# A change to a kernel

A Trainium2 kernel in raw Bass. Each change is traced through the code before it is run; then its result is given, and at the end why.

## The inputs

From the reference program:

~~~python
kernel_name = 'mk_conv_attn_hybrid_d2_conv_nchw128_r4_524494'
~~~

The reference program's inputs, by name, type and shape:

~~~text
x: float32 [8, 32, 16, 16]
L0_conv_w_off: float32 [18, 32, 3, 3]
L0_conv_b_off: float32 [18]
L0_conv_w_dcn: float32 [32, 32, 3, 3]
L1_attn_v_matrix: float32 [4, 8, 1, 32, 32]
L1_attn_q_matrix: float32 [4, 8, 1, 32, 32]
L1_ffn_gate_w: float32 [16, 32]
L1_ffn_gate_b: float32 [16]
L1_ffn_weight1: float32 [16, 33, 128]
L1_ffn_weight2: float32 [16, 129, 32]
~~~

## The kernel

This version passes the check below. Parts that the changes do not touch are left out, as marked.

~~~python
from contextlib import ExitStack
import numpy as np
import concourse.bass as bass
from concourse import mybir
F32 = mybir.dt.float32
ACT = mybir.ActivationFunctionType
ALU = mybir.AluOpType
AX = mybir.AxisListType
B, C, H, W = 8, 32, 16, 16
T = H * W
TAPS, KS = 9, 3
LAYERS, HEADS = 4, 8
E, HID, TOPK = 16, 128, 8
EPS = 1e-5
P = 128
GB = P // C
G = B // GB
PAIRS = GB // 2
HALVES = 2
HR = H // HALVES
PH = HR * W
CUTS = ((0, 6, 0), (6, 10, 4), (10, 16, 8))
WIN = 8
SLOT = WIN * WIN
NWIN = len(CUTS) ** 2
OC = 2 * TAPS
BO = GB * OC
# ... lines 28 to 34 left out
BANDS = len(CUTS)
MOST = (TAPS + 1) // 2
# ... lines 37 to 40 left out
    return next(first for a, b, first in CUTS if a <= v < b)
# ... lines 42 to 75 left out
def build(nc, ap):
# ... lines 77 to 79 left out
    with ExitStack() as ctx:
        def sb(name, shape):
            return ctx.enter_context(nc.sbuf_tensor(name, shape, F32))
        def sem(name):
            return ctx.enter_context(nc.semaphore(name))
        table = sb("table", [P, all_w])
        at = {}
        o = 0
        for n in list(FIRST) + [n for n in consts if n not in FIRST]:
            at[n] = table[:, o:o + consts[n].shape[1]]
            o += consts[n].shape[1]
# ... lines 91 to 98 stand in the diff
        gate_w = sb("gate_w", [P, G, P])
        gate_b = sb("gate_b", [E, T])
        w1 = sb("w1", [P, E // 4, HID])
        b1 = sb("b1", [E, HID])
        w2 = sb("w2", [P, E, C])
        b2 = sb("b2", [E, C])
        warm = sb("warm", [P, T])
        eps = sb("eps", [P, 1])
# ... lines 107 to 120 stand in the diff
        wts = [sb(f"wts{g}", [P, PAIRS, CHUNKS, T]) for g in range(G)]
        samp = [sb(f"samp{g}", [P, 2 * MOST, T]) for g in range(G)]
        far_pos = sb("far_pos", [P, HALVES, BO])
# ... lines 124 to 129 stand in the diff
        ln_s = sb("ln_s", [P, 2, 7, G, 2 * GB])
        z_t = [[sb(f"z_t{n}_{g}", [P, 2, P]) for g in range(G)] for n in range(2)]
        z = [[sb(f"z{n}_{g}", [P, T]) for g in range(G)] for n in range(2)]
# ... lines 133 to 148 left out
        pool_e = sb("pool_e", [P, E, B])
        hid_d = sb("hid_d", [P, 4, 4 * 5 * B])
        ex_d = sb("ex_d", [P, B, C])
# ... lines 152 to 161 stand in the diff
        logit_ps = [bank[0], bank[1]]
        route_ps = [bank[1], bank[5]]
        pool_ps = [bank[4], bank[7]]
        rep_ps = [bank[0], bank[1]]
# ... lines 166 to 187 stand in the diff
        @block.sync
        def _(sp):
# ... lines 190 to 196 stand in the diff
            sp.dma_start(v_d[:], ap["v_d"]).then_inc(s["vd_in"], 16)
            sp.dma_start(gate_w[:], ap["gate_w"]).then_inc(s["ffn_in"], 16)
            sp.dma_start(gate_b[:], ap["gate_b"]).then_inc(s["ffn_in"], 16)
            sp.dma_start(w1[:], ap["w1"]).then_inc(s["ffn_in"], 16)
            sp.dma_start(b1[:], ap["b1"]).then_inc(s["ffn_in"], 16)
            sp.dma_start(w2[:], ap["w2"]).then_inc(s["ffn_in"], 16)
            sp.dma_start(b2[:], ap["b2"]).then_inc(s["ffn_in"], 16)
            for g in range(G):
                sp.wait_ge(s["y_done"], g + 1)
                sp.dma_start(ap["out"][g], y[g][:]).then_inc(s["out_done"], 16)
            sp.wait_ge(s["out_done"], 16 * G)
        FFN_IN = 16 * 6
        @block.gpsimd
        def _(pool):
# ... lines 211 to 217 stand in the diff
            count = [0]
            def link(ins):
                count[0] += 1
                ins.then_inc(s["vector_op"], 1)
                dve.wait_ge(s["vector_op"], count[0])
# ... lines 223 to 235 left out
            def group_norm(g):
                dve.wait_ge(s["x0_in"] if g == 0 else s["x1_in"], 16)
                link(dve.bn_stats(gn_stats[:, g, :], x_in[g][:]))
                r = gn_r
                dve.bn_aggr(gn_mv[:, g, :], gn_stats[:, g, :]).then_inc(s["gn_var"], 1)
                dve.wait_ge(s["gn_var"], g + 1)
# ... lines 242 to 273 stand in the diff
            def product(g, u):
                r, h = UNITS[u]
                dve.wait_ge(s["hat_done"], 2 * g + h + 1)
                n = 2 * TAPS
                d = hat[g][h][:, r * n * 2 * WIN:(r + 1) * n * 2 * WIN].rearrange("p (s a) -> p s a", s=n)
                out = prod[g][u].rearrange("p (s m) -> p s m", s=n).rearrange("p s (y x) -> p s y x", x=WIN)
# ... lines 280 to 294 stand in the diff
                q = slice(CUTS[band][0] * W, CUTS[band][1] * W)
                m = q.stop - q.start
                dve.wait_ge(s["smp_mm"], n + 1)
                dve.tensor_copy(samp[g][:, 0:MOST, q],
# ... lines 299 to 308 stand in the diff
                dve.tensor_tensor(
                    far_hat.rearrange("p (n q) -> p n q", q=W),
                    far_pos[:].rearrange("p h c -> p (h c)").unsqueeze(2).broadcast_to([P, n, W]),
                    at["count_up"].unsqueeze(1).broadcast_to([P, n, W]), ALU.subtract).then_inc(s["far_dist"][g], 1)
                dve.wait_ge(s["far_abs"][g], 1)
                dve.tensor_scalar(far_hat, far_hat, 1.0, 1.0, ALU.min, ALU.subtract).then_inc(s["far_pos"][g], 1)
                dve.wait_ge(s["far_pos"][g], HALVES + 1)
                hats = far_hat.rearrange("p (h b n) -> p h b n", h=HALVES, b=GB)
                for h in range(HALVES):
                    for k in range(TAPS):
# ... lines 319 to 323 left out
                        dve.tensor_tensor(far_prod.rearrange("p b (y x) -> p b y x", x=W),
                                          hy.unsqueeze(3).broadcast_to([P, GB, H, W]),
                                          hx.unsqueeze(2).broadcast_to([P, GB, H, W]),
                                          ALU.mult).then_inc(s["far_prod"][g], 1)
                        dve.wait_ge(s["far_smp"][g], step_at + 1)
                        q = slice(h * PH, (h + 1) * PH)
                        for b in range(GB):
                            parity, m = slot_of(b, k)
                            rows = slice(b * C, (b + 1) * C)
                            dve.tensor_copy(samp[g][rows, parity * MOST + m, q],
# ... lines 334 to 340 stand in the diff
                dve.wait_ge(s["ln_sq"][g], n + 1)
                dve.tensor_reduce(st(1), seg(ln_sq[g][:]), AX.X, ALU.add).then_inc(s["ln_var"][g], 1)
            def ln_scale(n, g):
# ... lines 344 to 347 left out
                dve.tensor_tensor(seg(z_t[n][g][:].rearrange("p h q -> p (h q)")), seg(tok_ps[g][:, 0:T]),
                                  st(6).unsqueeze(2).broadcast_to([P, 2 * GB, C]), ALU.mult).then_inc(s["zt_done"][g], 1)
# ... lines 350 to 370 left out
            def experts():
# ... lines 372 to 395 left out
                for g in range(G):
                    b = slice(g * GB, (g + 1) * GB)
                    dve.tensor_tensor(ex_d[:, b], bank[7][:, 0:C].unsqueeze(1).broadcast_to([P, GB, C]),
                                      at["own_image"][:, b].unsqueeze(2).broadcast_to([P, GB, C]),
                                      ALU.mult).then_inc(s["ex_done"], 1)
                for g in range(G):
                    dve.wait_ge(s["y_mm"], g + 1)
# ... lines 403 to 443 stand in the diff
            chain_gram(0, 0)
            ln_variance(0, 1)
# ... lines 446 to 465 left out
            ln_variance(1, 1)
            ln_scale(1, 1)
# ... lines 468 to 476 stand in the diff
            act.dma_start(w_off[:], ap["w_off"]).then_inc(s["woff_in"], 16)
            act.wait_ge(s["eps_set"], 1)
            act.activation(prob[:, 0:1], eps[:, 0:1], ACT.Sqrt).then_inc(s["act_table"], 1)
# ... lines 480 to 493 stand in the diff
                for i, n in enumerate((4, 4, 1)):
                    act.wait_ge(s["win_mm"], 3 * g + i + 1)
                    act.copy(win_t[g][:, 4 * i:4 * i + n].rearrange("p w q -> p (w q)"),
                             win_ps[i][:, 0:n * P]).then_inc(s["win_done"], 1)
            def magnitude(g, h):
                act.wait_ge(s["dist"], 2 * g + h + 1)
                act.activation(hat[g][h][:], hat[g][h][:], ACT.Abs).then_inc(s["hat_abs"], 1)
            def evacuate(g, e):
                f = g * EVACS + e
                r, h, ms = BANKS[e]
                act.wait_ge(s["tr_bank"], f + 1)
                if len(ms) == 1:
                    act.copy(wts[g][:, :, LAST, h * PH:(h + 1) * PH],
                             ring[f % len(ring)][:, 0:PAIRS * P].rearrange("p (r q) -> p r q", r=PAIRS)
                             ).then_inc(s["evac"], 1)
                else:
                    act.copy(wts[g][:, r, ms[0]:ms[0] + 4, h * PH:(h + 1) * PH],
                             ring[f % len(ring)][:].rearrange("p (m q) -> p m q", m=4)).then_inc(s["evac"], 1)
            def sampled(g, band):
                n = BANDS * g + band
                q = slice(CUTS[band][0] * W, CUTS[band][1] * W)
                m = q.stop - q.start
                act.wait_ge(s["smp_mm"], n + 1)
# ... lines 517 to 522 stand in the diff
                act.activation(far_hat, far_hat, ACT.Abs).then_inc(s["far_abs"][g], 1)
                for n in range(HALVES * TAPS):
                    act.wait_ge(s["far_tr"][g], n + 1)
                    if n:
                        act.wait_ge(s["far_smp"][g], n)
                    for i in range(2):
                        act.copy(far_wts[:, 4 * i:4 * i + 4].rearrange("p w q -> p (w q)"),
                                 smp_ps[i][:]).then_inc(s["far_wts"][g], 1)
            def ln_square(n, g):
                act.wait_ge(s["ln_mm"][g], n + 1)
                act.activation(ln_sq[g][:], tok_ps[g][:, 0:T], ACT.Square).then_inc(s["ln_sq"][g], 1)
            def ln_root(n, g):
                act.wait_ge(s["ln_var"][g], n + 1)
                act.activation(ln_s[:, n, 3, g, :], ln_s[:, n, 1, g, :], ACT.Sqrt, bias=eps[:, 0:1],
                               scale=1.0 / C).then_inc(s["ln_std"][g], 1)
# ... lines 538 to 540 left out
            def chain_heads(l, g):
                act.wait_ge(s["qg_mm"][g], l + 1)
                act.copy(qg[g][:], tok_ps[g][:, 0:HEADS * C]).then_inc(s["qg_done"][g], 1)
            def chain_repeat(l, g):
                act.wait_ge(s["rep_mm"][g], l + 1)
                act.copy(gram_r[g][:], rep_ps[g][:, 0:P]).then_inc(s["rep_done"][g], 1)
            def chain_next(l, g):
                act.wait_ge(s["next_mm"][g], l + 1)
                act.copy(gram[g][:], chain_ps[g][:, 2 * P:3 * P]).then_inc(s["gram_done"][g], 1)
            def chain_move(l, g):
                act.wait_ge(s["move_mm"][g], l + 1)
# ... lines 552 to 574 stand in the diff
            evacuate(0, 9)
            sampled(0, 0)
            evacuate(1, 0)
            evacuate(1, 1)
            sampled(0, 1)
            evacuate(1, 2)
# ... lines 581 to 599 stand in the diff
            ln_square(0, 1)
            ln_root(0, 1)
# ... lines 602 to 634 left out
            for h in range(2):
                act.wait_ge(s["rt_mm"], h + 1)
                act.copy(route_t[:, h, :], route_ps[h][:, 0:P]).then_inc(s["rt_done"], 1)
            act.wait_ge(s["hid_mm"], 1)
            act.wait_ge(s["hid_set"], 1)
# ... lines 640 to 648 stand in the diff
            def keep_busy(n):
                pe.wait_ge(s["warm_set"], 1)
                for _ in range(n):
                    pe.matmul(warm_ps[:, 0:T], warm[:, 0:P], warm[:], start=True, stop=True)
# ... lines 653 to 678 stand in the diff
                    mm = pe.transpose(win_ps[w // 4][:, w % 4 * P:(w % 4 + 1) * P],
                                      gn_win[g][:, w:w + 2].rearrange("p w q -> p (w q)"), ident)
                    if w % 4 == 3 or w == NWIN - 1:
# ... lines 682 to 689 stand in the diff
                for e in [e for e in range(EVACS) if BANKS[e][:2] == (r, h)]:
# ... lines 691 to 698 stand in the diff
                        mm = pe.transpose(ring[f % len(ring)][:, i * P:(i + 1) * P],
                                          prod[g][unit_at(rr, h)][:, m * P:(m + 1) * P], ident)
                    mm.then_inc(s["tr_bank"], 1)
            def sample(g, band):
                n = BANDS * g + band
                pe.wait_ge(s["evac"], EVACS * g + (EVACS if band else EVACS // 2))
                if n == 0:
                    pe.wait_ge(s["win_done"], 6)
                    pe.wait_ge(s["psum_set"], 1)
                else:
                    pe.wait_ge(s["smp0_done"], n)
                if n > 1:
                    pe.wait_ge(s["smp1_done"], n - 1)
                y0, y1, _ = CUTS[band]
                for wx, (x0, x1_, _) in enumerate(CUTS):
                    win = BANDS * band + wx
                    for parity in range(2):
                        rows = slice(parity * SLOT, (parity + 1) * SLOT)
                        ps = smp_ps[(2 * n + parity) % 3][:, 0:MOST * (y1 - y0) * W].rearrange("p (j y x) -> p j y x", j=MOST, x=W)
                        for b in range(GB):
                            r, i = divmod(b, 2)
                            m0 = (TAPS * i + 1 - parity) // 2
                            m = MOST - (parity != i)
                            w = wts[g][rows, r, m0:m0 + m].rearrange("q m (y x) -> q m y x", x=W)
                            mm = pe.matmul(ps[b * C:(b + 1) * C, 0:m, :, x0:x1_],
                                           win_t[g][rows, (win - parity) % NWIN, b * C:(b + 1) * C],
# ... lines 725 to 746 stand in the diff
                    pe.wait_ge(s["far_prod"][g], n + 1)
                    if n:
                        pe.wait_ge(s["far_wts"][g], 2 * n)
                    for b in range(GB):
                        for w in range(2):
                            mm = pe.transpose(smp_ps[b // 2][:, (2 * b + w) % 4 * P:((2 * b + w) % 4 + 1) * P],
                                              far_prod[:, b, w * P:(w + 1) * P], ident)
                    mm.then_inc(s["far_tr"][g], 1)
                    pe.wait_ge(s["far_wts"][g], 2 * n + 2)
                    if n:
                        pe.wait_ge(s["far_done"][g], GB * n)
                    for b in range(GB):
                        for w in range(2):
                            mm = pe.matmul(smp_ps[2][b * C:(b + 1) * C, 0:P],
                                           far_win[:, w, b * C:(b + 1) * C], far_wts[:, 2 * b + w, :],
                                           start=(w == 0), stop=(w == 1), tile_position=(0, b * C),
                                           skip_group_check=True)
                    mm.then_inc(s["far_smp"][g], 1)
                pe.wait_ge(s["far_done"][g], GB * HALVES * TAPS)
            def center(n, g):
                src = (x1, x2)[n]
                if n == 0:
                    pe.wait_ge(s["x1_done"], g + 1)
                else:
                    pe.wait_ge(s["x2_done"][g], 1)
                for h in range(2):
                    mm = pe.matmul(tok_ps[g][:, h * P:(h + 1) * P], src[g][:, h * P:(h + 1) * P], at["center"],
                                   start=True, stop=True)
                mm.then_inc(s["ln_mm"][g], 1)
            def gram_start(g):
                pe.wait_ge(s["zt_done"][g], 1)
                for h in range(2):
                    mm = pe.matmul(tok_ps[g][:, 0:P], z_t[0][g][:, h, :], z_t[0][g][:, h, :], start=(h == 0), stop=(h == 1))
                mm.then_inc(s["gram_mm"][g], 1)
            def z_back(n, g):
                pe.wait_ge(s["zt_done"][g], n + 1)
                for h in range(2):
                    mm = pe.transpose((ch_ps, tok_ps)[n][g][:, h * P:(h + 1) * P], z_t[n][g][:, h, :], ident)
                mm.then_inc(s["z_tr"][g], 1)
# ... lines 786 to 788 left out
            def chain_part(l, g):
                pe.wait_ge(s["qg_done"][g], l + 1)
                pe.wait_ge(s["vd_in"], 16)
                for k in range(HEADS // 4):
                    for r in range(4):
                        h = 4 * k + r
                        mm = pe.matmul(chain_ps[g][r * C:(r + 1) * C, 0:P], qg[g][:, h * C:(h + 1) * C], v_d[:, l, h, :],
# ... lines 796 to 831 left out
            def experts():
# ... lines 833 to 840 left out
                pe.matmul(bank[6][:, 0:P], b1[:], at["expert_columns"][0:E, :], start=True, stop=False,
                          skip_group_check=True)
                for h in range(2):
                    pe.wait_ge(s["rt_done"], h + 1)
                    for g in range(G):
                        mm = pe.matmul(pool_ps[g][:, 0:GB * E], z_t[1][g][:, h, :],
# ... lines 847 to 856 left out
                for j in range(E // 4):
                    mm = pe.matmul(bank[6][:, 4 * B * j:4 * B * (j + 1)], w1[:, j, :],
# ... lines 859 to 861 left out
                pe.matmul(bank[7][:, 0:C], at["expert_columns"][0:E, :], b2[:], start=True, stop=False,
                          skip_group_check=True)
                pe.wait_ge(s["hid_done"], 1)
                for e in range(4):
                    for q in range(4):
                        mm = pe.matmul(bank[7][q * 4 * B:(q + 1) * 4 * B, 0:C], hid_d[:, q, e * 4 * B:(e + 1) * 4 * B],
                                       w2[:, 4 * q + e, :], start=False, stop=(e == 3),
                                       tile_position=(0, q * 4 * B), skip_group_check=True)
                mm.then_inc(s["ex_mm"], 1)
                fill(2, bank[0])
                for g in range(G):
                    pe.wait_ge(s["ex_done"], g + 1)
                    pe.wait_ge(s["x2_done"][g], 1)
                    pe.matmul(ch_ps[g][:, 0:T], ex_d[:, g * GB:(g + 1) * GB, :].rearrange("p b o -> p (b o)"), route[:],
# ... lines 876 to 887 stand in the diff
            transposes(0, 1, 1)
            sample(0, 0)
            transposes(1, 0, 0)
            sample(0, 1)
# ... lines 892 to 917 stand in the diff
            chain_gram(0, 0)
            chain_move(0, 0, 0)
# ... lines 920 to 961 left out
            center(1, 1)
            gate_start()
# ... lines 964 to 972 stand in the diff
    import concourse.bacc as bacc
    from concourse.bass_utils import run_bass_kernel_spmd
    f = np.float32
    consts = constants()
# ... lines 977 to 988 stand in the diff
    a["q_t"] = np.tile(q, (GB, 1, 1))
    v = np.asarray(L1_attn_v_matrix)[:, :, 0].transpose(3, 0, 1, 2)
# ... lines 991 to 1011 left out
~~~

## The check

Each version is built for the chip and then run in the instruction-level simulator with its race detector on. The run must end, and the outputs must be finite and agree with the reference within bounds. A version can fail by a data race, a semaphore race, a deadlock, NaN or inf, wrong values, a read of memory that it has not written, or a refusal by the build. The simulator fills memory that was never written with NaN and refuses most reads of bytes that still belong to an earlier tile.

## Change 1, to the kernel above

~~~diff
--- before.py
+++ after.py
@@ -91,8 +91,8 @@
         ident = at["identity"]
         same_image3 = at["same_image"].rearrange("p (b c) -> p b c", b=GB)
         x_in = [sb(f"x_in{g}", [P, T]) for g in range(G)]
-        w_off = sb("w_off", [P, TAPS, BO])
-        b_off = sb("b_off", [P, OC])
+        w_off = sb("w_off", [P, KS * C + 1])
+        b_off = w_off[:, KS * C:KS * C + 1]
         w_k = sb("w_k", [P, TAPS, C])
         q_t = sb("q_t", [P, LAYERS, HEADS * C])
         v_d = sb("v_d", [P, LAYERS, HEADS, P])
@@ -107,14 +107,14 @@
         gn_stats = sb("gn_stats", [P, G, 6])
         gn_mv = sb("gn_mv", [P, G, 2])
         gn_r = sb("gn_r", [P, G, 6])
-        gn_sh = [sb(f"gn_sh{g}", [P, KS, H + 2, W]) for g in range(G)]
+        gn_p = [sb(f"gn_p{g}", [P, H, W + 2]) for g in range(G)]
+        gn_a = [sb(f"gn_a{g}", [P, GB, H + 2, W]) for g in range(G)]
         gn_win = [sb(f"gn_win{g}", [P, NWIN + 1, SLOT]) for g in range(G)]
-        near_base = sb("near_base", [P, HALVES, OC * WIN])
         win_t = [sb(f"win_t{g}", [P, NWIN, P]) for g in range(G)]
-        off = [sb(f"off{g}", [P, HALVES, BO]) for g in range(G)]
-        near_max = sb("near_max", [P, G])
-        near_ok = sb("near_ok", [P, G])
-        is_far = ctx.enter_context(nc.sbuf_tensor("is_far", [1, G], mybir.dt.int32))
+        off_t = sb("off_t", [P, G, T])
+        near_max = sb("near_max", [P, 1])
+        near_ok = sb("near_ok", [P, 1])
+        is_far = ctx.enter_context(nc.sbuf_tensor("is_far", [1, 1], mybir.dt.int32))
         hat = [[sb(f"hat{g}_{h}", [P, BO * WIN]) for h in range(HALVES)] for g in range(G)]
         prods = [sb(f"prod{g}", [P, len(UNITS), UNIT]) for g in range(G)]
         prod = [[prods[g][:, u] for u in range(len(UNITS))] for g in range(G)]
@@ -124,6 +124,7 @@
         far_hat = prods[0][:, 0:2].rearrange("p u n -> p (u n)")
         far_prod = prod[0][2][:, 0:GB * T].rearrange("p (b n) -> p b n", b=GB)
         far_wts = prod[0][3][:, 0:GB * T].rearrange("p (w n) -> p w n", n=P)
+        far_src = [prod[0][2 + w][:, GB * T:GB * T + P] for w in range(2)]
         far_win = sb("far_win", [P, 2, P])
         x1 = [sb(f"x1_{g}", [P, T]) for g in range(G)]
         ln_sq = [sb(f"ln_sq{g}", [P, T]) for g in range(G)]
@@ -152,10 +153,14 @@
         y = [sb(f"y{g}", [P, T]) for g in range(G)]
         bank = [ctx.enter_context(nc.psum_tensor(f"bank{i}", [P, 512], F32)) for i in range(8)]
         ring = [bank[i] for i in RING]
-        off_ps = [[bank[0], bank[1]], [bank[6], bank[7]]]
-        win_ps = [bank[3], bank[4], bank[5]]
+        rpl_ps = [[bank[b][:, 0:T] for b in range(GB)],
+                  [bank[b][:, 0:T] for b in range(GB - 1)] + [bank[7][:, T:2 * T]]]
+        offc_ps = bank[7][:, 0:T]
+        off_ps = [bank[6][:, 0:T], bank[6][:, T:2 * T]]
+        count_ps = bank[6][0:1, 2 * T - 1:2 * T]
+        win_ps = [bank[4], bank[5], bank[3]]
         smp_ps = [bank[3], bank[4], bank[5]]
-        conv_ps = bank[6]
+        conv_ps = [bank[6], bank[2]]
         tok_ps = [bank[7], bank[6]]
         chain_ps = [bank[5], bank[4]]
         ch_ps = [bank[3], bank[2]]
@@ -166,22 +171,21 @@
         warm_ps = bank[7]
         s = {n: sem(n) for n in (
             "x0_in", "x1_in", "tab0_in", "tab1_in", "woff_in", "wk_in", "qv_in", "vd_in", "ffn_in",
-            "warm_set", "hid_set", "eps_set", "pad_set", "gn_var", "gn_std", "pad_done", "left_done", "right_done", "wins_done",
-            "base_set", "off_mm",
-            "off_read", "win_mm", "win_done", "dist", "hat_abs", "hat_done", "near_ok", "near_mm", "near_done", "prod",
+            "warm_set", "hid_set", "eps_set", "pad_set", "gn_var", "gn_std", "pad_done", "wins_done",
+            "rpl_mm", "rpl_act", "rpl_dve", "offc_mm", "offc_done", "off_mm", "win_mm", "win_done", "dist", "hat_abs", "hat_done", "near_ok", "near_mm", "near_done", "prod",
             "tr_bank", "evac", "psum_set", "smp_mm", "smp0_done", "smp1_done", "co_mm", "x1_done",
             "lg_mm", "top_done", "prob_done", "route_done", "rt_mm", "rt_done",
             "pl_mm", "pl_done", "sp_mm", "sp_done", "hid_mm", "hid_done", "ex_mm", "ex_done",
             "y_mm", "y_done", "out_done", "vector_op", "act_table")}
-        for n in ("far_pos", "far_win_mm", "far_win", "far_dist", "far_abs", "far_prod", "far_tr", "far_wts", "far_smp", "far_done",
+        for n in ("far_pos", "far_src", "far_win_mm", "far_win", "far_dist", "far_abs", "far_prod", "far_tr", "far_wts", "far_smp", "far_done",
                   "ln_mm", "ln_sq", "ln_var", "ln_std", "zt_done", "z_tr", "z_done", "gram_mm", "gram_done",
                   "qg_mm", "qg_done", "part_mm", "part_done", "rep_mm", "rep_done", "step_mm", "step_done", "ga_mm", "ga_done",
                   "move_mm", "move_done", "next_mm", "att_mm", "x2_done"):
             s[n] = [sem(f"{n}{g}") for g in range(G)]
         block = ctx.enter_context(nc.Block())
-        def far_part(engine, g, out_of_line):
-            flag = engine.value_load(is_far[0:1, g:g + 1], min_val=0, max_val=1)
-            name = f"{engine.engine.name}_{g}"
+        def far_part(engine, out_of_line):
+            flag = engine.value_load(is_far[0:1, 0:1], min_val=0, max_val=1)
+            name = engine.engine.name
             engine.br_ne(flag, 0, f"far_{name}", f"near_{name}")
             out_of_line.append((name, nc.cur_bb))
             nc.switch_bb(f"near_{name}")
@@ -190,7 +194,6 @@
             sp.dma_start(x_in[0][:], ap["x"][0]).then_inc(s["x0_in"], 16)
             sp.dma_start(x_in[1][:], ap["x"][1]).then_inc(s["x1_in"], 16)
             sp.dma_start(table[:, :first_w], ap["table"][:, :first_w]).then_inc(s["tab0_in"], 16)
-            sp.dma_start(b_off[:], ap["b_off"]).then_inc(s["tab0_in"], 16)
             sp.dma_start(table[:, first_w:], ap["table"][:, first_w:]).then_inc(s["tab1_in"], 16)
             sp.dma_start(w_k[:], ap["w_k"]).then_inc(s["wk_in"], 16)
             sp.dma_start(q_t[:], ap["q_t"]).then_inc(s["qv_in"], 16)
@@ -211,7 +214,8 @@
             pool.memset(warm[:], 0.0).then_inc(s["warm_set"], 1)
             pool.memset(eps[:], EPS).then_inc(s["eps_set"], 1)
             for g in range(G):
-                pool.memset(gn_sh[g][:], 0.0).then_inc(s["pad_set"], 1)
+                pool.memset(gn_p[g][:], 0.0).then_inc(s["pad_set"], 1)
+                pool.memset(gn_a[g][:], 0.0).then_inc(s["pad_set"], 1)
             pool.memset(hid_d[:], 0.0).then_inc(s["hid_set"], 1)
         @block.vector
         def _(dve):
@@ -242,32 +246,25 @@
                 link(dve.tensor_scalar(r[:, g, 0:1], gn_mv[:, g, 1:2], EPS, None, ALU.add))
                 inverse_root(r[:, g, 0:1], r[:, g, 2:3], s["gn_std"], g + 1, r[:, g, 1:2], r[:, g, 3:4], r[:, g, 5:6],
                              r[:, g, 4:5])
-                dve.wait_ge(s["pad_set"], g + 1)
-                dve.tensor_scalar(gn_sh[g][:, 1, 1:H + 1], x_in[g][:].rearrange("p (h w) -> p h w", h=H),
+                dve.wait_ge(s["pad_set"], 2 * g + 1)
+                dve.tensor_scalar(gn_p[g][:, :, 1:W + 1], x_in[g][:].rearrange("p (h w) -> p h w", h=H),
                                   gn_mv[:, g, 0:1], r[:, g, 4:5], ALU.subtract, ALU.mult).then_inc(s["pad_done"], 1)
-                dve.wait_ge(s["pad_done"], g + 1)
-                dve.tensor_copy(gn_sh[g][:, 2, 1:H + 1, 0:W - 1],
-                                gn_sh[g][:, 1, 1:H + 1, 1:W]).then_inc(s["right_done"], 1)
-            def near_table():
-                dve.wait_ge(s["tab0_in"], 32)
-                dve.tensor_tensor(
-                    near_base[:].rearrange("p h (c j) -> p h c j", j=WIN),
-                    at["near_base"].rearrange("p (h n) -> p h n", h=HALVES).rearrange("p h (c j) -> p h c j", j=WIN),
-                    b_off[:].unsqueeze(1).unsqueeze(3).broadcast_to([P, HALVES, OC, WIN]),
-                    ALU.add).then_inc(s["base_set"], 1)
+            def replicated(g, b):
+                dve.wait_ge(s["pad_set"], 2 * g + 2)
+                dve.wait_ge(s["rpl_mm"], g + 1)
+                dve.tensor_copy(gn_a[g][0:KS * C, b, 1:H + 1].rearrange("p y x -> p (y x)"),
+                                rpl_ps[g][b][0:KS * C]).then_inc(s["rpl_dve"], 1)
             def distances(g, h):
-                dve.wait_ge(s["off_mm"], 2 * g + h + 1)
                 if g == 0 and h == 0:
-                    dve.wait_ge(s["base_set"], 1)
+                    dve.wait_ge(s["tab0_in"], 16)
+                dve.wait_ge(s["off_mm"], g + 1)
                 dve.tensor_tensor(
                     hat[g][h][:].rearrange("p (b n) -> p b n", b=GB).rearrange("p b (c j) -> p b c j", j=WIN),
-                    off_ps[g][h][:, 0:BO].rearrange("p (b c) -> p b c", b=GB).unsqueeze(3).broadcast_to([P, GB, OC, WIN]),
-                    near_base[:, h].rearrange("p (c j) -> p c j", j=WIN).unsqueeze(1).broadcast_to([P, GB, OC, WIN]),
+                    off_ps[g][:, h * P:(h + 1) * P].rearrange("p (b c) -> p b c", b=GB)[:, :, 0:OC]
+                    .unsqueeze(3).broadcast_to([P, GB, OC, WIN]),
+                    at["near_base"].rearrange("p (h n) -> p h n", h=HALVES)[:, h].rearrange("p (c j) -> p c j", j=WIN)
+                    .unsqueeze(1).broadcast_to([P, GB, OC, WIN]),
                     ALU.add).then_inc(s["dist"], 1)
-                dve.tensor_tensor(
-                    off[g][:, h].rearrange("p (b c) -> p b c", b=GB),
-                    off_ps[g][h][:, 0:BO].rearrange("p (b c) -> p b c", b=GB),
-                    b_off[:].unsqueeze(1).broadcast_to([P, GB, OC]), ALU.add).then_inc(s["off_read"], 1)
             def cap(g, h):
                 dve.wait_ge(s["hat_abs"], 2 * g + h + 1)
                 dve.tensor_scalar(hat[g][h][:], hat[g][h][:], 1.0, 1.0, ALU.min, ALU.subtract).then_inc(s["hat_done"], 1)
@@ -280,15 +277,14 @@
                 dve.tensor_tensor(out, d[:, :, 0:WIN].unsqueeze(3).broadcast_to([P, n, WIN, WIN]),
                                   d[:, :, WIN:2 * WIN].unsqueeze(2).broadcast_to([P, n, WIN, WIN]),
                                   ALU.mult).then_inc(s["prod"], 1)
-            def largest(g):
-                dve.wait_ge(s["off_read"], 2 * g + 2)
-                link(dve.tensor_reduce(near_max[:, g:g + 1], off[g][:].rearrange("p h c -> p (h c)"), AX.X, ALU.max,
+            def largest():
+                dve.wait_ge(s["offc_done"], G)
+                link(dve.tensor_reduce(near_max[:], off_t[:].rearrange("p g q -> p (g q)"), AX.X, ALU.max,
                                        apply_absolute_value=True))
-                dve.tensor_scalar(near_ok[:, g:g + 1], near_max[:, g:g + 1], 1.0, None,
-                                  ALU.is_le).then_inc(s["near_ok"], 1)
+                dve.tensor_scalar(near_ok[:], near_max[:], 1.0, None, ALU.is_le).then_inc(s["near_ok"], 1)
             def decide():
                 dve.wait_ge(s["near_mm"], 1)
-                dve.tensor_scalar(is_far[0:1, :], bank[6][0:1, 0:G], float(P), None,
+                dve.tensor_scalar(is_far[0:1, :], count_ps, float(P), None,
                                   ALU.is_lt).then_inc(s["near_done"], 1)
             def sampled(g, band):
                 n = BANDS * g + band
@@ -299,10 +295,12 @@
                                 smp_ps[2 * n % 3][:, 0:MOST * m].rearrange("p (j q) -> p j q", q=m)).then_inc(s["smp0_done"], 1)
             def far_conv(g):
                 dve.wait_ge(s["tab1_in"], 16)
+                dve.wait_ge(s["far_win_mm"][g], 1)
                 grid = at["grid"].rearrange("p (h c) -> p h c", h=HALVES)
                 for h in range(HALVES):
                     dve.tensor_tensor(
-                        far_pos[:, h].rearrange("p (b c) -> p b c", b=GB), off[g][:, h].rearrange("p (b c) -> p b c", b=GB),
+                        far_pos[:, h].rearrange("p (b c) -> p b c", b=GB),
+                        smp_ps[1][:, h * P:(h + 1) * P].rearrange("p (b c) -> p b c", b=GB)[:, :, 0:OC],
                         grid[:, h].unsqueeze(1).broadcast_to([P, GB, OC]), ALU.add).then_inc(s["far_pos"][g], 1)
                 dve.wait_ge(s["far_pos"][g], HALVES)
                 n = HALVES * BO
@@ -334,7 +332,7 @@
                                             smp_ps[2][rows, 0:P]).then_inc(s["far_done"][g], 1)
             def x1_sum(g):
                 dve.wait_ge(s["co_mm"], g + 1)
-                dve.tensor_tensor(x1[g][:], conv_ps[:, 0:T], x_in[g][:], ALU.add).then_inc(s["x1_done"], 1)
+                dve.tensor_tensor(x1[g][:], conv_ps[g][:, 0:T], x_in[g][:], ALU.add).then_inc(s["x1_done"], 1)
             seg = lambda a: a.rearrange("p (s c) -> p s c", c=C)
             def ln_variance(n, g):
                 st = lambda k: ln_s[:, n, k, g, :]
@@ -403,41 +401,40 @@
                     dve.tensor_tensor(y[g][:], ch_ps[g][:, 0:T], x2[g][:], ALU.add).then_inc(s["y_done"], 1)
             out_of_line = []
             dve.memset(smp_ps[2][:], 0.0).then_inc(s["psum_set"], 1)
-            near_table()
-            for g in range(G):
-                group_norm(g)
+            group_norm(0)
+            replicated(0, 2)
+            replicated(0, 3)
+            group_norm(1)
             distances(0, 0)
+            distances(0, 1)
             cap(0, 0)
             product(0, 0)
-            distances(0, 1)
+            cap(0, 1)
             product(0, 1)
-            cap(0, 1)
             product(0, 2)
             distances(1, 0)
+            distances(1, 1)
             product(0, 3)
             cap(1, 0)
             product(1, 0)
-            distances(1, 1)
-            largest(0)
-            largest(1)
             sampled(0, 0)
+            largest()
+            cap(1, 1)
             product(1, 1)
-            cap(1, 1)
-            decide()
             sampled(0, 1)
             product(1, 2)
+            decide()
             sampled(0, 2)
             product(1, 3)
+            sampled(1, 0)
+            sampled(1, 1)
+            sampled(1, 2)
             dve.wait_ge(s["near_done"], 1)
-            far_part(dve, 0, out_of_line)
+            far_part(dve, out_of_line)
             x1_sum(0)
             ln_variance(0, 0)
-            sampled(1, 0)
             ln_scale(0, 0)
-            sampled(1, 1)
             gram_start(0)
-            sampled(1, 2)
-            far_part(dve, 1, out_of_line)
             x1_sum(1)
             chain_part(0, 0)
             chain_step(0, 0)
@@ -468,9 +465,10 @@
             dve.wait_ge(s["ffn_in"], FFN_IN)
             experts()
             dve.br(block.end_bb)
-            for g, (name, left) in enumerate(out_of_line):
+            for name, left in out_of_line:
                 nc.switch_bb(f"far_{name}", parent=left)
-                far_conv(g)
+                for g in range(G):
+                    far_conv(g)
                 dve.br(f"near_{name}")
         @block.scalar
         def _(act):
@@ -480,14 +478,20 @@
             def group_norm(g):
                 act.wait_ge(s["gn_var"], g + 1)
                 act.activation(gn_r[:, g, 1:2], gn_mv[:, g, 1:2], ACT.Sqrt, bias=eps[:, 0:1]).then_inc(s["gn_std"], 1)
-            def shifted(g):
+            def replicated(g, b):
+                act.wait_ge(s["pad_set"], 2 * g + 2)
+                act.wait_ge(s["rpl_mm"], g + 1)
+                act.copy(gn_a[g][0:KS * C, b, 1:H + 1].rearrange("p y x -> p (y x)"),
+                         rpl_ps[g][b][0:KS * C]).then_inc(s["rpl_act"], 1)
+            def biased(g):
+                act.wait_ge(s["offc_mm"], g + 1)
+                act.activation(off_t[:, g], offc_ps, ACT.Identity, bias=b_off).then_inc(s["offc_done"], 1)
+            def window_sources(g):
                 act.wait_ge(s["pad_done"], g + 1)
-                act.copy(gn_sh[g][:, 0, 1:H + 1, 1:W], gn_sh[g][:, 1, 1:H + 1, 0:W - 1]).then_inc(s["left_done"], 1)
-            def window_sources(g):
-                whole = gn_sh[g][:, 1, 1:H + 1]
+                whole = gn_p[g][:, :, 1:W + 1]
                 for n, wy in enumerate((0, 1, 2, 0)):
                     rows = whole[:, wy * WIN // 2:wy * WIN // 2 + WIN]
-                    cuts = bass.AP(rows.tensor, rows.offset, [rows.ap[0], [WIN // 2, 3 if n < 3 else 1], [W, WIN], [1, WIN]])
+                    cuts = bass.AP(rows.tensor, rows.offset, [rows.ap[0], [WIN // 2, 3 if n < 3 else 1], [W + 2, WIN], [1, WIN]])
                     act.copy(gn_win[g][:, 3 * n:min(3 * n + 3, NWIN + 1)].rearrange("p w (y x) -> p w y x", x=WIN),
                              cuts).then_inc(s["wins_done"], 1)
             def windows_t(g):
@@ -517,6 +521,9 @@
                 act.copy(samp[g][:, MOST:2 * MOST, q],
                          smp_ps[(2 * n + 1) % 3][:, 0:MOST * m].rearrange("p (j q) -> p j q", q=m)).then_inc(s["smp1_done"], 1)
             def far_conv(g):
+                for w in range(2):
+                    act.copy(far_src[w].rearrange("p (y x) -> p y x", x=W),
+                             gn_p[g][:, w * HR:(w + 1) * HR, 1:W + 1]).then_inc(s["far_src"][g], 1)
                 act.wait_ge(s["far_win_mm"][g], 1)
                 act.copy(far_win[:].rearrange("p w q -> p (w q)"), smp_ps[0][:, 0:2 * P]).then_inc(s["far_win"][g], 1)
                 act.wait_ge(s["far_dist"][g], 1)
@@ -552,23 +559,27 @@
                 act.copy(z[0][g][:], ch_ps[g][:, 0:T]).then_inc(s["move_done"][g], 1)
             out_of_line = []
             group_norm(0)
-            shifted(0)
+            replicated(0, 0)
+            replicated(0, 1)
+            window_sources(0)
             group_norm(1)
-            window_sources(0)
-            shifted(1)
-            window_sources(1)
+            biased(0)
             magnitude(0, 0)
+            magnitude(0, 1)
             windows_t(0)
-            magnitude(0, 1)
+            for b in range(GB):
+                replicated(1, b)
             evacuate(0, 0)
             evacuate(0, 1)
+            biased(1)
+            window_sources(1)
             evacuate(0, 2)
             evacuate(0, 3)
             evacuate(0, 4)
+            evacuate(0, 5)
+            evacuate(0, 6)
             magnitude(1, 0)
             windows_t(1)
-            evacuate(0, 5)
-            evacuate(0, 6)
             magnitude(1, 1)
             evacuate(0, 7)
             evacuate(0, 8)
@@ -581,19 +592,18 @@
             evacuate(1, 3)
             evacuate(1, 4)
             sampled(0, 2)
-            act.wait_ge(s["near_done"], 1)
-            far_part(act, 0, out_of_line)
-            sampled(1, 0)
             evacuate(1, 5)
             evacuate(1, 6)
-            ln_square(0, 0)
-            ln_root(0, 0)
+            sampled(1, 0)
             evacuate(1, 7)
             evacuate(1, 8)
             evacuate(1, 9)
             sampled(1, 1)
             sampled(1, 2)
-            far_part(act, 1, out_of_line)
+            act.wait_ge(s["near_done"], 1)
+            far_part(act, out_of_line)
+            ln_square(0, 0)
+            ln_root(0, 0)
             chain_heads(0, 0)
             chain_repeat(0, 0)
             z_copy(0, 0)
@@ -640,9 +650,10 @@
             act.activation(hid_d[:].rearrange("p q (e n) -> p q e n", e=4)[:, :, :, 0:B],
                            bank[6][:, 0:P].rearrange("p (q e n) -> p q e n", q=4, e=4), ACT.Gelu).then_inc(s["hid_done"], 1)
             act.br(block.end_bb)
-            for g, (name, left) in enumerate(out_of_line):
+            for name, left in out_of_line:
                 nc.switch_bb(f"far_{name}", parent=left)
-                far_conv(g)
+                for g in range(G):
+                    far_conv(g)
                 act.br(f"near_{name}")
         @block.tensor
         def _(pe):
@@ -653,26 +664,44 @@
             def fill(n, out):
                 for _ in range(n):
                     pe.matmul(out[:, 0:P], warm[:, 0:P], warm[:, 0:P], start=True, stop=True)
-            def offsets(g, h):
-                if h == 0:
-                    pe.wait_ge(s["pad_done"], g + 1)
-                    pe.wait_ge(s["pad_set"], g + 1)
-                if g == 0 and h == 0:
+            def replicate(g):
+                pe.wait_ge(s["pad_done"], g + 1)
+                if g == 0:
+                    pe.wait_ge(s["tab0_in"], 16)
+                else:
+                    pe.wait_ge(s["rpl_act"], 2)
+                    pe.wait_ge(s["rpl_dve"], 2)
+                for dx in range(KS):
+                    for b in range(GB):
+                        rows = slice(b * C, (b + 1) * C)
+                        mm = pe.matmul(rpl_ps[g][b][dx * C:(dx + 1) * C].rearrange("p (y x) -> p y x", x=W),
+                                       ident[rows, rows], gn_p[g][rows, :, dx:dx + W],
+                                       start=True, stop=True, tile_position=(b * C, dx * C))
+                mm.then_inc(s["rpl_mm"], 1)
+            def offsets(g):
+                if g == 0:
                     pe.wait_ge(s["woff_in"], 16)
-                for t in range(TAPS):
-                    dx, dy = (1, 0, 2)[t // KS], t % KS
-                    if h == 0 and t == KS:
-                        pe.wait_ge(s["left_done"], g + 1)
-                    if h == 0 and t == 2 * KS:
-                        pe.wait_ge(s["right_done"], g + 1)
-                    rows = gn_sh[g][:, dx, h * HR + dy:h * HR + dy + HR].rearrange("p y x -> p (y x)")
-                    mm = pe.matmul(off_ps[g][h][:, 0:BO], rows, w_off[:, KS * dy + dx, :],
-                                   start=(t == 0), stop=(t == TAPS - 1))
+                    pe.wait_ge(s["rpl_act"], 2)
+                    pe.wait_ge(s["rpl_dve"], 2)
+                else:
+                    pe.wait_ge(s["rpl_act"], 2 + GB)
+                    pe.wait_ge(s["offc_done"], 1)
+                for dy in range(KS):
+                    for b in range(GB):
+                        mm = pe.matmul(offc_ps[b * C:(b + 1) * C], w_off[:, dy * C:(dy + 1) * C],
+                                       gn_a[g][:, b, dy:dy + H].rearrange("p y x -> p (y x)"),
+                                       start=(dy == 0), stop=(dy == KS - 1), tile_position=(0, b * C),
+                                       skip_group_check=True)
+                mm.then_inc(s["offc_mm"], 1)
+            def offsets_t(g):
+                pe.wait_ge(s["offc_done"], g + 1)
+                for h in range(HALVES):
+                    mm = pe.transpose(off_ps[g][:, h * P:(h + 1) * P], off_t[:, g, h * P:(h + 1) * P], ident)
                 mm.then_inc(s["off_mm"], 1)
             def windows_t(g):
                 pe.wait_ge(s["wins_done"], 4 * g + 4)
                 if g == 0:
-                    pe.wait_ge(s["tab0_in"], 32)
+                    pe.wait_ge(s["rpl_dve"], 2)
                 else:
                     pe.wait_ge(s["win_done"], 3)
                 for w in range(NWIN):
@@ -682,8 +711,8 @@
                         mm.then_inc(s["win_mm"], 1)
             def count_near():
                 pe.wait_ge(s["tab1_in"], 16)
-                pe.wait_ge(s["near_ok"], G)
-                pe.matmul(bank[6][0:1, 0:G], at["ones"], near_ok[:], start=True, stop=True).then_inc(s["near_mm"], 1)
+                pe.wait_ge(s["near_ok"], 1)
+                pe.matmul(count_ps, at["ones"], near_ok[:], start=True, stop=True).then_inc(s["near_mm"], 1)
             def transposes(g, r, h):
                 u = unit_at(r, h)
                 pe.wait_ge(s["prod"], len(UNITS) * g + u + 1)
@@ -691,8 +720,8 @@
                     f = g * EVACS + e
                     if f >= len(ring):
                         pe.wait_ge(s["evac"], f - len(ring) + 1)
-                    elif f:
-                        pe.wait_ge(s["off_read"], f)
+                    elif f == 0:
+                        pe.wait_ge(s["rpl_act"], 2 + GB)
                     ms = BANKS[e][2]
                     chunks = [(r, m) for m in ms] if len(ms) > 1 else [(0, LAST), (1, LAST)]
                     for i, (rr, m) in enumerate(chunks):
@@ -725,22 +754,27 @@
                                            w[:, :, y0:y1, x0:x1_],
                                            start=True, stop=True, tile_position=(parity * SLOT, b * C))
                 mm.then_inc(s["smp_mm"], 1)
-            def contract(g):
-                if g == 0:
-                    pe.wait_ge(s["wk_in"], 16)
-                else:
-                    pe.wait_ge(s["x1_done"], g)
-                for k in range(TAPS):
+            def contract(g, taps, first=None, last=None):
+                pe.wait_ge(s["wk_in"], 16)
+                pe.wait_ge(s["smp0_done"], BANDS * (g + 1))
+                pe.wait_ge(s["smp1_done"], BANDS * (g + 1))
+                for k in taps:
                     for b in range(GB):
                         parity, m = slot_of(b, k)
                         rows = slice(b * C, (b + 1) * C)
-                        mm = pe.matmul(conv_ps[rows, 0:T], w_k[rows, k, :], samp[g][rows, parity * MOST + m, :],
+                        mm = pe.matmul(conv_ps[g][rows, 0:T], w_k[rows, k, :], samp[g][rows, parity * MOST + m, :],
                                        start=(k == 0), stop=(k == TAPS - 1), tile_position=(b * C, b * C),
                                        skip_group_check=True)
-                mm.then_inc(s["co_mm"], 1)
+                        if first is not None and k == 0 and b == 0:
+                            mm.then_inc(first, 1)
+                if last is not None:
+                    mm.then_inc(last, 1)
             def far_conv(g):
+                pe.wait_ge(s["far_src"][g], 2)
                 for w in range(2):
-                    mm = pe.transpose(smp_ps[0][:, w * P:(w + 1) * P], gn_sh[g][:, 1, 1 + w * HR:1 + (w + 1) * HR].rearrange("p y x -> p (y x)"), ident)
+                    pe.transpose(smp_ps[0][:, w * P:(w + 1) * P], far_src[w], ident)
+                for h in range(HALVES):
+                    mm = pe.transpose(smp_ps[1][:, h * P:(h + 1) * P], off_t[:, g, h * P:(h + 1) * P], ident)
                 mm.then_inc(s["far_win_mm"][g], 1)
                 pe.wait_ge(s["far_win"][g], 1)
                 for n in range(HALVES * TAPS):
@@ -876,12 +910,14 @@
                               start=True, stop=True).then_inc(s["y_mm"], 1)
             out_of_line = []
             keep_busy(12)
-            offsets(0, 0)
-            offsets(0, 1)
+            replicate(0)
+            offsets(0)
+            offsets_t(0)
             windows_t(0)
-            offsets(1, 0)
+            replicate(1)
             transposes(0, 0, 0)
-            offsets(1, 1)
+            offsets(1)
+            offsets_t(1)
             transposes(0, 1, 0)
             windows_t(1)
             transposes(0, 0, 1)
@@ -892,26 +928,22 @@
             count_near()
             transposes(1, 1, 0)
             sample(0, 2)
-            pe.wait_ge(s["near_done"], 1)
-            pe.wait_ge(s["smp0_done"], BANDS)
-            pe.wait_ge(s["smp1_done"], BANDS)
-            far_part(pe, 0, out_of_line)
-            contract(0)
+            contract(0, range(TAPS))
+            transposes(1, 0, 1)
             sample(1, 0)
-            transposes(1, 0, 1)
-            center(0, 0)
             transposes(1, 1, 1)
             sample(1, 1)
+            sample(1, 2)
+            pe.wait_ge(s["near_done"], 1)
+            far_part(pe, out_of_line)
+            contract(1, range(0, 5), first=s["co_mm"])
+            center(0, 0)
+            contract(1, range(5, TAPS), last=s["co_mm"])
             gram_start(0)
-            sample(1, 2)
+            z_back(0, 0)
             pe.wait_ge(s["qv_in"], 16)
             chain_heads(0, 0)
             chain_repeat(0, 0)
-            pe.wait_ge(s["smp0_done"], 2 * BANDS)
-            pe.wait_ge(s["smp1_done"], 2 * BANDS)
-            far_part(pe, 1, out_of_line)
-            contract(1)
-            z_back(0, 0)
             chain_part(0, 0)
             center(0, 1)
             chain_step(0, 0)
@@ -964,9 +996,13 @@
             z_back(1, 1)
             experts()
             pe.br(block.end_bb)
-            for g, (name, left) in enumerate(out_of_line):
+            for name, left in out_of_line:
                 nc.switch_bb(f"far_{name}", parent=left)
-                far_conv(g)
+                pe.wait_ge(s["smp0_done"], 2 * BANDS)
+                pe.wait_ge(s["smp1_done"], 2 * BANDS)
+                for g in range(G):
+                    far_conv(g)
+                contract(0, range(TAPS))
                 pe.br(f"near_{name}")
 def kernel(x, L0_conv_w_off, L0_conv_b_off, L0_conv_w_dcn, L1_attn_v_matrix, L1_attn_q_matrix,
            L1_ffn_gate_w, L1_ffn_gate_b, L1_ffn_weight1, L1_ffn_weight2):
@@ -977,12 +1013,12 @@
     names = list(FIRST) + [n for n in consts if n not in FIRST]
     a = {"table": np.concatenate([consts[n] for n in names], axis=1)}
     a["x"] = np.asarray(x).reshape(G, P, T)
-    wo = np.asarray(L0_conv_w_off).reshape(OC, C, TAPS).transpose(1, 2, 0)
-    w = np.zeros((GB, C, TAPS, GB, OC), f)
-    for b in range(GB):
-        w[b, :, :, b] = wo
-    a["w_off"] = w.reshape(P, TAPS, GB * OC)
-    a["b_off"] = np.tile(np.asarray(L0_conv_b_off)[None], (P, 1))
+    wo = np.asarray(L0_conv_w_off).transpose(3, 1, 2, 0)
+    w = np.zeros((GB, C, KS, C), f)
+    w[:KS, :, :, :OC] = wo
+    bias = np.zeros((GB, C), f)
+    bias[:, :OC] = np.asarray(L0_conv_b_off)
+    a["w_off"] = np.concatenate([w.reshape(P, KS * C), bias.reshape(P, 1)], axis=1)
     wd = np.asarray(L0_conv_w_dcn).reshape(C, C, TAPS).transpose(2, 1, 0)
     a["w_k"] = np.tile(wd.transpose(1, 0, 2), (GB, 1, 1))
     q = np.asarray(L1_attn_q_matrix)[:, :, 0].transpose(3, 0, 1, 2).reshape(C, LAYERS, HEADS * C)
~~~

### Trace

1. The hunks in order.
   - `w_off` becomes [P, 97], and `b_off` is its last column.
   - `gn_sh` gives way to `gn_p` [P,16,18] and `gn_a` [P,4,18,16]. `off` gives way to `off_t`. `near_max`, `near_ok` and `is_far` shrink to one column.
   - `far_src` is new, in `prod[0][2]` and `prod[0][3]`.
   - PSUM: `rpl_ps` (banks 0-3, then 0,1,2,7), `offc_ps` (bank 7 low), `off_ps` and `count_ps` (bank 6), `win_ps` reordered, `conv_ps` on banks 6 and 2.
   - Semaphores: `rpl_*`, `offc_*` and `far_src` in; `off_read`, `base_set`, `left_done` and `right_done` out. `far_part` is taken once.
   - SP loses the `b_off` DMA; Pool has four padding memsets.
   - DVE, ACT and PE bodies and orders change; host packing changes.

2. Table semaphore. `tab0_in` now gets one DMA, 16. The printed waits are 16 in `distances` and `replicate`. `windows_t(0)` no longer waits on it, but `replicate(0)` precedes it on PE. Identity and `near_base` were covered by the same semaphore before. Closed.

3. Padding. The memsets run gn_p0, gn_a0, gn_p1, gn_a1, so `pad_set` is 1,2,3,4. DVE waits `2 * g + 1` (1, 3) and the replicated copies wait `2 * g + 2` (2, 4). Partitions 96-127 and the border rows of `gn_a` are therefore zero before the full 128-row matmul reads them, through `rpl_act`.

4. Replicate. For dx=0, b=0: out is bank 0 partitions 0-31, lhsT is a 32x32 identity block, rhs is 16x16 with pitch 18, tile (0,0). For dx=2, b=3: partitions 64-95, tile (96,64). Do different row tiles meet in one bank, which the Trainium skill's PSUM page forbids? Each b has its own bank (0,1,2,3, or 0,1,2,7), so no bank has two row tiles. Closed.

5. Convolution meaning. `gn_a[dx*32+c, b, 1+y, x]` equals `gn_p[b*32+c, y, x+dx]`. `w_off` is [dx,c,dy,o] from `transpose(3, 1, 2, 0)`. Rows 96-127 and columns 18-31 are zero. The three dy matmuls accumulate per b in separate quadrants of bank 7, so each start clears only its own quadrant. Bias column partition b*32+o holds the bias for o. ACT never waits on `woff_in`, but `offc_mm` comes from PE, which waited on it. Correct.

6. Bank 7. Can `replicate(1)` write its upper half while ACT reads the lower half in `biased(0)`? PE has already waited `offc_done` 1 in `offsets_t(0)`. Can `offsets(1)` write while ACT copies the upper half? It waits `rpl_act` 2+4=6. Banks 0-2 are refilled after `rpl_act` 2 and `rpl_dve` 2. `windows_t(0)` reuses bank 3 after `rpl_dve` 2. The bank 5 memset precedes those DVE copies. All closed.

7. Ring. `RING` is not printed. The old code wrote bank 6 in `contract(0)` and bank 7 in `center(0,0)` amid transposes; with banks 3-5 taken by samples and old waits `off_read` f, this is consistent with banks 2,0,1. The new f==0 wait is `rpl_act` 6, after all reads of banks 0-2.

8. Bank 6. `offsets_t(1)` writes the upper half while DVE may read the lower half in `distances(0, 1)`? PE's preceding `transposes(0, 0, 0)` waits `prod` at least 1, and `product(0, 0)` is issued after both distances on DVE's strict FIFO. `count_near` waits `near_ok`, issued after `distances(1, 1)`. `contract(0)` writes the same bank as `count_ps`: it waits `smp0_done` 3, incremented by `sampled(0, 2)`, which follows `decide()` on DVE. Every pair is ordered.

9. Distances. in0 is [P,4,18,8] with steps 32,1,0: three free dims, the count `product` already uses for its broadcast. The bias is now inside `off_t`; `near_base` without bias is right.

10. Deadlock, early part. PE: replicate(0), offsets(0), offsets_t(0), windows_t(0), replicate(1), transposes f=0,1. ACT reaches `biased(0)` after `group_norm(1)`, which needs only DVE's `gn_var` 2. ACT copies all four of group 1 before `evacuate(0, 0)`. Then `biased(1)` needs offsets(1), issued after f=0,1 only. No cycle.

11. Deadlock, middle. With ring 3, f=9 waits `evac` 7, which is `evacuate(0, 6)`, before `magnitude(1, 0)` on ACT. `sample(0, 0)` needs `win_done` 6; ACT gets there after dist 3, which DVE issues after `off_mm` 2. DVE's `sampled(0, 0)` precedes `cap(1, 1)`, while ACT's `magnitude(1, 1)` needs only dist 4, already issued. f=10 waits `evac` 8. `count_near` needs `largest`, after `sampled(0, 0)`: fine. Last: f=19 waits `evac` 17, which is `evacuate(1, 6)`, ahead of ACT's `sampled(1, 0)`; `sample(1, 1)` needs 20, given before ACT's `sampled(1, 1)`.

12. Split contraction. The first matmul of `contract(1)` raises `co_mm` to 1; the Trainium skill says MATMULs complete in program order, so bank 6 is finished. DVE reads bank 6 while PE fills bank 2, whose ring use ended at `evac` 19. `center(0, 0)` waits `x1_done` 1 and writes bank 7, so bank 2's accumulation is untouched. The last matmul gives `co_mm` 2. `z_back(0, 0)` writes bank 3 after all samples are read. `tok_ps[1]`, bank 6, follows `x1_done` 2.

13. Far path. `far_src` occupies columns 1024-1151 of a UNIT of 18*64=1152; `far_prod` and `far_wts` end at 1024. PE waits `far_src` 2, transposes into banks 3 and 4, and signals on the last. DVE reads bank 4 and ACT bank 3. The next PE write to bank 4 waits `far_prod`, later on DVE. Group 1's overwrite of `far_src` follows `far_win_mm` of group 0. PE ends each group on `far_done`, then redoes `contract(0)` before any `co_mm`. All three engines branch on one flag after `near_done`. Sound.

14. Space. `w_off` with `b_off` -2276, `gn` +4608, `near_base` -1152, offsets +896: about 2 KiB growth, and the total cannot be formed.

15. Forecast: no fault found. The riskiest access is `contract(0)` writing bank 6 beside `decide()`'s read, closed by `pe.wait_ge(s["smp0_done"], BANDS * (g + 1))`. The remaining doubt lies in unprinted lines such as `RING`. The version is expected to pass.

Verdict before the run: it passes the check (chance of passing: 85 in 100).

### Result

The version read memory that it had not written, or went out of bounds.

~~~text
RuntimeError: Attempt to read data for psum tensor bank3 (id: 4) accessed memory that's partially uninitialized
~~~

## Trying a fix

The message says that a read of `bank3` covers PSUM bytes that nothing wrote. It fits ACT's or DVE's reads of `smp_ps[0]`, first `sampled(0, 0)` on DVE: band 0 gives m = 96, so it reads columns 0:480. For parity 0, images 1 and 3 get only `MOST - 1` = 4 matmul slots, leaving columns 384:480 of partitions 32-63 and 96-127 to an earlier writer. The old window transposes filled all 512 columns of bank 3 and bank 4, and the memset filled bank 5. The reordered `win_ps` gives bank 3 only window 8, columns 0:128; `replicate(0)` reaches 256. Bank 5 is now filled twice. The repair is to fill bank 3 before sampling. Restoring that order does so; `windows_t(0)` already waits `rpl_dve` 2. Moving the memset would instead need ordering before `replicate(0)`.

~~~diff
--- before.py
+++ after.py
@@ -159,5 +159,5 @@
         off_ps = [bank[6][:, 0:T], bank[6][:, T:2 * T]]
         count_ps = bank[6][0:1, 2 * T - 1:2 * T]
-        win_ps = [bank[4], bank[5], bank[3]]
+        win_ps = [bank[3], bank[4], bank[5]]
         smp_ps = [bank[3], bank[4], bank[5]]
         conv_ps = [bank[6], bank[2]]
~~~

Four transposes again write every column of bank 3 and of bank 4, while the memset covers bank 5, so each sampling read finds written bytes. Both users of `win_ps` follow the list, and no tensor or semaphore count changes. The wait for `rpl_dve` 2 orders the earlier bank 3 read before the first transpose. The remaining risk is a later fault, such as one in the split contraction or the far path, that this stop hid. Chance of passing: 85 in 100.

The patched version passed the check.

The run confirms that restoring the bank order cures the fault; no chip ran the patched version. It gives up the reorder of `win_ps` and adds no wait. The copy in `sampled(0, 0)` still takes columns 384:480 that its own matmuls leave out for two images. They now hold leftover window values, as before the change.

The try names ACT's reads of `smp_ps[0]` too, but those do not fit the message. In `sampled`, ACT reads bank 3 only for band 1, columns 0:320, and the earlier band 0 matmuls wrote at least columns 0:384 on every partition. Only DVE's band 0 copy reaches unwritten columns.

Clearing `smp_ps[0]` in place of `smp_ps[2]` is another place to mend. The ordering before `replicate(0)` that it needs is already printed: `group_norm(0)` follows the memset on DVE and raises `pad_done`, for which `replicate(0)` waits.

## Why change 1 failed

The simulator follows which bytes of PSUM were written, so a copy may cover only columns that some earlier write or memset reached on the same partitions. Matmuls that fill fewer slots than the copy reads pass this check only where the missing columns were written before. Before the change, the two groups of four windows and the memset together supplied that for all three sampling banks.

On a chip the copy would take whatever PSUM holds. Each image has nine taps and 5 + 4 written slots, so the fifth slot is likely never contracted. `slot_of` is not printed, and a chip was not run.

The trace in hindsight. Step 1 listed "`win_ps` reordered", but no later step followed what the reorder left unwritten. Step 6 says "The bank 5 memset precedes those DVE copies": this checks the order of the memset and assumes that bank 5 is still the bank that needs it. Steps 8, 11 and 12 follow the samples by their order only and never compare columns written with columns copied.

The printed lines were enough: `enumerate((4, 4, 1))`, the new `win_ps`, `m = MOST - (parity != i)`, and the copy of `0:MOST * m` from `smp_ps[2 * n % 3]`.

Step 15 named an ordering in bank 6 as the riskiest access, although the danger lay in coverage of bank 3. Steps 7, 11 and 12 use a ring of three banks, 2, 0 and 1, which is an inference, since `RING` is not printed; the patched version's pass agrees with it but does not show it. The byte sums of step 14 recount correctly.

To carry over. When PSUM banks are reassigned in a kernel whose copies read more columns than the matmuls write, recount for each bank which partitions and columns any earlier write or memset covers before its first copy. Check too that each memset still names the bank left short.
